# A change to a kernel

A Trainium2 kernel in Tile for eight cores. Each change is traced through the code before it is run; then its result is given, and at the end why.

## The inputs

From the reference program:

~~~python
kernel_name = 'mk_early_fusion_d1_tok_img768_r4_a2e494'
~~~

The reference program's inputs, by name, type and shape, before any split over the cores:

~~~text
x: bfloat16 [64, 1, 96, 96]
txt: bfloat16 [64, 128, 192]
L0_tok_W: bfloat16 [192, 256]
L0_attn_ln_g: bfloat16 [192]
L0_attn_ln_b: bfloat16 [192]
L0_attn_W_qkv: bfloat16 [192, 576]
L0_attn_b_qkv: bfloat16 [576]
L0_attn_qn_g: bfloat16 [16]
L0_attn_qn_b: bfloat16 [16]
L0_attn_kn_g: bfloat16 [16]
L0_attn_kn_b: bfloat16 [16]
L0_attn_W_proj: bfloat16 [192, 192]
L0_attn_b_proj: bfloat16 [192]
L0_ffn_gumbel_weights: bfloat16 [3]
L0_ffn_n1l_g: bfloat16 [192]
L0_ffn_n1l_b: bfloat16 [192]
L0_ffn_n1s_g: bfloat16 [192]
L0_ffn_n1s_b: bfloat16 [192]
L0_ffn_w_qkv: bfloat16 [192, 576]
L0_ffn_w_proj: bfloat16 [192, 192]
L0_ffn_b_proj: bfloat16 [192]
L0_ffn_n2l_g: bfloat16 [192]
L0_ffn_n2l_b: bfloat16 [192]
L0_ffn_n2s_g: bfloat16 [192]
L0_ffn_n2s_b: bfloat16 [192]
L0_ffn_w_fc1: bfloat16 [192, 768]
L0_ffn_b_fc1: bfloat16 [768]
L0_ffn_w_fc2: bfloat16 [768, 192]
L0_ffn_b_fc2: bfloat16 [192]
~~~

## The kernel

This version passes the check below.

~~~python
from concourse import act_sets, bass, mybir
from concourse.kernels.custom_comms.operand import DstId, remote_transfer
from concourse.libnrt import PhysicalAddress, get_dma_mask_from_physical, logical_to_physical_core_id
from concourse.masks import make_identity
F32 = mybir.dt.float32
BF = mybir.dt.bfloat16
ACTF = mybir.ActivationFunctionType
ALU = mybir.AluOpType
AX = mybir.AxisListType
EPS = 1e-5
DEN_LIMIT = 2.0 ** 62
LN_LIMIT = 42.9
LAG_LN = 2
LAG_DEN = 4
LAG_QH = 0
N_ARMS = 256
SEND_ENGINES = 8
TPARTS = (((0, 128, 0),), ((0, 128, 164),), ((0, 64, 128), (64, 100, 292)))
STAGGER = 7
PREP_AT = 8
MLP_LAG = 0
LN_EXP_SET = [a.name for a in act_sets.SETS].index("natural_log_exp_and_others")
VEC = ["attn_ln_g", "attn_ln_b", "ffn_n1s_g", "ffn_n1s_b", "ffn_n1l_g", "ffn_n1l_b",
       "ffn_n2s_g", "ffn_n2s_b", "ffn_n2l_g", "ffn_n2l_b"]
VI = {n: i for i, n in enumerate(VEC)}
def input_shard_spec():
    return {}
def kernel(tc, ins, outs):
    nc = tc.nc
    W = lambda n: ins["L0_" + n]
    out_d = outs[0]
    pid = nc.sync.partition_id()
    pid_act = nc.scalar.partition_id()
    import contextlib
    from itertools import chain
    def every_other(g):
        for r in g:
            yield r
            yield r
    es = contextlib.ExitStack()
    with es:
        cp = es.enter_context(tc.sbuf_pool(name="const", bufs=1))
        wp = es.enter_context(tc.sbuf_pool(name="work", bufs=2))
        pS = es.enter_context(tc.psum_pool(name="ps", bufs=2))
        pQ = es.enter_context(tc.psum_pool(name="pq", bufs=2))
        pM = es.enter_context(tc.psum_pool(name="pm", bufs=2))
        dp = es.enter_context(tc.tile_pool(name="dram", bufs=2, space=bass.MemoryType.DRAM))
        def c(shape, dt, name):
            return cp.tile(shape, dt, name=name)
        def keep_clock(y):
            nc.tensor.matmul(y, lhsT=ident[:], rhs=sel.rearrange("p r m -> p (r m)")[:, 0:256], start=True, stop=True, skip_group_check=True)
        def ps_s(dt=F32):
            return pS.tile([128, 2, 512], dt, name="s", tag="s")
        def ps_o():
            return pM.tile([128, 512], F32, name="o", tag="m")
        def ps_q(shape, dt=F32):
            return pQ.tile(shape, dt, name="q", tag="q")
        def ps_m(shape, dt=F32):
            return pM.tile(shape, dt, name="m", tag="m")
        nc.scalar.add_instruction(mybir.InstLoadActFuncSet(
            name=nc.get_next_instruction_name(), engine=mybir.EngineType.Activation, act_func_set_id=LN_EXP_SET))
        ident = c([128, 128], BF, "ident")
        make_identity(nc, ident[:])
        ximt = [wp.tile([128, 4352], BF, name="xe", tag="xe", bufs=4) for _ in range(2)]
        xim = [z[:, 0:2304].rearrange("p (n w) -> p n w", n=24) for z in ximt]
        txt = [c([128, 2, 192], BF, f"txt{p}") for p in range(4)]
        h0s = [c([128, 192], F32, f"h0_{p}") for p in range(4)]
        for t in h0s:
            nc.vector.memset(t[:], 0.0)
        def load_img(i, n_act=0):
            for jj in range(8):
                eng, r = (nc.sync, pid) if jj < 8 - n_act else (nc.scalar, pid_act)
                src = ins["x"][bass.ds(r * 4 + (32 if i == 0 else 0), 4)].rearrange("b c (nh i) w -> i (b c nh) w", i=16)
                eng.dma_start(out=xim[i][16 * jj:16 * jj + 16, :, 0:89], in_=src[:, :, jj:jj + 89])
        def load_txt(p):
            off = 32 + 2 * p if p < 2 else 2 * (p - 2)
            src = ins["txt"][bass.ds(pid * 4 + off, 2)].rearrange("b (i t) c -> (b i) (t c)", t=2)
            nc.sync.dma_start(out=txt[p].rearrange("p t c -> p (t c)"), in_=src)
        raws = wp.tile([128, 4352], BF, name="xe", tag="xe", bufs=4)
        wt_raw = raws[:, 0:512].rearrange("p (k n) -> p k n", k=2)
        wq1_raw = raws[:, 512:1664].rearrange("p (k n) -> p k n", k=2)
        wq2_raw = raws[:, 1664:2816].rearrange("p (k n) -> p k n", k=2)
        w1_raw = raws[:, 2816:4352].rearrange("p (k n) -> p k n", k=2)
        vrow = c([16, 192], BF, "vrow")
        brow = ximt[0][:, 2304:2880]
        load_txt(0)
        nc.scalar.dma_start(out=wt_raw[:, 0], in_=W("tok_W")[0:128, :])
        nc.scalar.dma_start(out=wt_raw[0:64, 1], in_=W("tok_W")[128:192, :])
        for n in VEC[:2]:
            nc.scalar.dma_start(out=vrow[VI[n]:VI[n] + 1, :], in_=W(n)[:].unsqueeze(0))
        nc.scalar.dma_start(out=wq1_raw[:, 0], in_=W("attn_W_qkv")[0:128, :])
        nc.scalar.dma_start(out=wq1_raw[0:64, 1], in_=W("attn_W_qkv")[128:192, :])
        nc.scalar.dma_start(out=brow[64:65, :], in_=W("attn_b_qkv")[:].unsqueeze(0))
        load_img(0, 2)
        qkg = c([16, 3], BF, "qkg")
        for i, n in enumerate(["attn_qn_g", "attn_qn_b", "attn_kn_g"]):
            nc.sync.dma_start(out=qkg[:, i:i + 1], in_=W(n)[:].unsqueeze(1))
        for n in VEC[2:]:
            nc.sync.dma_start(out=vrow[VI[n]:VI[n] + 1, :], in_=W(n)[:].unsqueeze(0))
        load_txt(1)
        wp1_raw = c([65, 3, 192], BF, "wp1_raw")
        nc.vector.memset(wp1_raw[64:65, 1:3, :], 0.0)
        nc.gpsimd.dma_start(out=wp1_raw[64:65, 0, :], in_=W("attn_b_proj")[:].unsqueeze(0))
        nc.gpsimd.dma_start(out=wp1_raw[0:64], in_=W("attn_W_proj")[:, :].rearrange("(j p) c -> p j c", p=64))
        nc.gpsimd.dma_start(out=wq2_raw[:, 0], in_=W("ffn_w_qkv")[0:128, :])
        nc.gpsimd.dma_start(out=wq2_raw[0:64, 1], in_=W("ffn_w_qkv")[128:192, :])
        gum = c([128, 3], BF, "gum")
        nc.gpsimd.dma_start(out=gum[:], in_=W("ffn_gumbel_weights")[:].partition_broadcast(128))
        biasr = c([1, 192], BF, "biasr")
        nc.sync.dma_start(out=biasr[:], in_=W("ffn_b_fc2")[:].unsqueeze(0))
        load_img(1)
        load_txt(2)
        load_txt(3)
        wp2_raw = c([65, 3, 192], BF, "wp2_raw")
        nc.vector.memset(wp2_raw[64:65, 1:3, :], 0.0)
        nc.sync.dma_start(out=wp2_raw[64:65, 0, :], in_=W("ffn_b_proj")[:].unsqueeze(0))
        nc.sync.dma_start(out=wp2_raw[0:64], in_=W("ffn_w_proj")[:, :].rearrange("(j p) c -> p j c", p=64))
        nc.sync.dma_start(out=w1_raw[:, 0], in_=W("ffn_w_fc1")[0:128, :])
        nc.sync.dma_start(out=w1_raw[0:64, 1], in_=W("ffn_w_fc1")[128:192, :])
        w2_raw = c([128, 6, 192], BF, "w2_raw")
        nc.sync.dma_start(out=w2_raw[:], in_=W("ffn_w_fc2")[:, :].rearrange("(k p) c -> p k c", p=128))
        b1row = c([6, 128], BF, "b1row")
        nc.sync.dma_start(out=b1row[:], in_=W("ffn_b_fc1")[:].rearrange("(k p) -> k p", p=128))
        epsb = c([128, 1], F32, "epsb")
        nc.vector.memset(epsb[:], EPS)
        ones = c([128, 128], BF, "ones")
        nc.vector.memset(ones[:], 1.0)
        qh = [c([128, 24, 32], BF, f"qh{i}") for i in range(4)]
        for t in qh:
            nc.vector.memset(t[:], 0.0)
        Vt = [c([128, 4, 12, 32], BF, f"V{p}") for p in range(4)]
        for t in Vt:
            nc.vector.memset(t[:, 0:2, :, 16:32], 0.0)
            nc.vector.memset(t[:, 2:4], 0.0)
            nc.vector.memset(t[:, 0:2, 0, 16:17], 1.0)
            nc.vector.memset(t[0:36, 2, 0, 16:17], 1.0)
            nc.vector.memset(t[64:100, 3, 0, 16:17], 1.0)
        OH = c([128, 6, 32], BF, "OH")
        nc.gpsimd.memset(OH[:], 0.0)
        nc.gpsimd.memset(OH[:, 0, 6:32], 1.0)
        for r in range(6):
            nc.gpsimd.memset(OH[:, r, r:r + 1], 1.0)
        OHT = c([128, 3, 32], BF, "OHT")
        nc.gpsimd.memset(OHT[:], 0.0)
        for j in range(3):
            nc.gpsimd.memset(OHT[0:36, j, j:j + 1], 1.0)
            nc.gpsimd.memset(OHT[64:100, j, j + 3:j + 4], 1.0)
        perm = c([65, 128], BF, "perm")
        nc.vector.memset(perm[:], 0.0)
        nc.vector.tensor_copy(perm[0:64].rearrange("p (g d) -> p g d", g=4)[:, :, 0:16],
                              ident[0:64, 0:64].rearrange("p (g d) -> p g d", g=4))
        nc.vector.memset(perm[64:65, 16:17], 1.0)
        rep = c([16, 128], BF, "rep")
        nc.vector.memset(rep[:], 0.0)
        for g in range(4):
            nc.vector.tensor_copy(rep[:, 32 * g:32 * g + 16], ident[0:16, 0:16])
        osb = [c([128, 3, 192], BF, f"osb{p}") for p in range(4)]
        for t in osb:
            nc.gpsimd.memset(t[:, 2, :], 0.0)
        wT = c([128, 2, 192], BF, "wT")
        wt_p = c([128, 2, 256], BF, "wt_p")
        for z, n in ((0, 128), (1, 64)):
            for k in range(2):
                nc.vector.tensor_copy(wt_p[0:n, z, 128 * k:128 * k + 128].rearrange("o (j i) -> o j i", j=8),
                                      wt_raw[0:n, z, :].rearrange("o (i k j) -> o k j i", k=2, j=8)[:, k])
        for k in range(2):
            t = ps_m([128, 192], BF)
            nc.tensor.transpose(t[:, 0:128], wt_p[:, 0, 128 * k:128 * k + 128], ident[:])
            nc.tensor.transpose(t[:, 128:192], wt_p[0:64, 1, 128 * k:128 * k + 128], ident[0:64, 0:64])
            nc.vector.tensor_copy(wT[:, k, :], t[:])
        vcol = c([128, 2, 10], BF, "vcol")
        vcf = c([128, 2, 10], F32, "vcf")
        def vec_cols(n0, n1):
            t = ps_m([128, 2, 16], BF)
            n = n1
            nc.tensor.transpose(t[:, 0, 0:n], vrow[0:n, 0:128], ident[0:n, 0:n])
            nc.tensor.transpose(t[0:64, 1, 0:n], vrow[0:n, 128:192], ident[0:n, 0:n])
            for d in (vcol, vcf):
                nc.vector.tensor_copy(d[:, 0, n0:n1], t[:, 0, n0:n1])
                nc.vector.tensor_copy(d[0:64, 1, n0:n1], t[0:64, 1, n0:n1])
        vec_cols(0, 2)
        WA = c([128, 2, 576], BF, "WA")
        wg = [wp.tile([128, 3, 192], F32, name="x2", tag="x2", bufs=3).rearrange("p a b -> p (a b)") for _ in range(2)]
        nc.vector.memset(wg[1][64:128, :], 0.0)
        nc.scalar.activation(wg[0], wq1_raw[:, 0, :], ACTF.Identity, scale=vcf[:, 0, 0:1])
        nc.scalar.activation(wg[1][0:64, :], wq1_raw[0:64, 1, :], ACTF.Identity, scale=vcf[0:64, 1, 0:1])
        bps = ps_s()
        for n0, n1, b in ((0, 512, 0), (512, 576, 1)):
            nc.tensor.matmul(bps[64:65, b, 0:n1 - n0], lhsT=vcol[:, 0, 1:2], rhs=wq1_raw[:, 0, n0:n1], start=True, stop=False)
            nc.tensor.matmul(bps[64:65, b, 0:n1 - n0], lhsT=vcol[0:64, 1, 1:2], rhs=wq1_raw[0:64, 1, n0:n1], start=False, stop=True)
        nc.vector.tensor_tensor(wg[1][64:65, 0:512], bps[64:65, 0, :], brow[64:65, 0:512], ALU.add)
        nc.vector.tensor_tensor(wg[1][64:65, 512:576], bps[64:65, 1, 0:64], brow[64:65, 512:576], ALU.add)
        cmean = c([128, 2, 24], F32, "cmean")
        for k in range(2):
            wgv = wg[k][:, 0:384].rearrange("p (h d) -> p h d", d=16)
            nc.vector.tensor_reduce(cmean[:, k], wgv, axis=AX.X, op=ALU.add)
            nc.vector.tensor_scalar(cmean[:, k], cmean[:, k], 1.0 / 16, None, op0=ALU.mult)
            nc.vector.tensor_tensor(WA[:, k, 0:384].rearrange("p (h d) -> p h d", d=16), wgv,
                                    cmean[:, k, :].unsqueeze(2).to_broadcast([128, 24, 16]), ALU.subtract)
            nc.scalar.copy(WA[:, k, 384:576], wg[k][:, 384:576])
        qk_ps = ps_m([128, 4])
        nc.tensor.matmul(qk_ps[:, 0:3], lhsT=rep[:], rhs=qkg[:], start=True, stop=True)
        qaff = c([128, 5], F32, "qaff")
        nc.vector.tensor_copy(qaff[:, 0:3], qk_ps[:, 0:3])
        nc.vector.tensor_scalar(qaff[:, 3:5], qaff[:, 0:2], qaff[:, 2:3], 0.25, op0=ALU.mult, op1=ALU.mult)
        def proj_w(raw, dst):
            t = ps_s()
            nc.tensor.matmul(t[:, 0, 0:384], lhsT=perm[:], rhs=raw[:, 0:2, :].rearrange("p j c -> p (j c)"), start=True, stop=True)
            nc.tensor.matmul(t[:, 1, 0:192], lhsT=perm[:], rhs=raw[:, 2, :], start=True, stop=True)
            nc.scalar.copy(dst[:, 0:2, :].rearrange("p j c -> p (j c)"), t[:, 0, 0:384])
            nc.scalar.copy(dst[:, 2, :], t[:, 1, 0:192])
        Wp1 = c([128, 3, 192], BF, "Wp1")
        xh_i = [0]
        lnb = c([128, 2], F32, "lnb")
        nc.vector.memset(lnb[:, 0:1], EPS * EPS)
        nc.vector.memset(lnb[:, 1:2], EPS)
        def rstd_of(mv, double, nm):
            l = wp.tile([128, 3], F32, name="l" + nm, tag="l" + nm)
            r = wp.tile([128, 3], F32, name="r" + nm, tag="r" + nm, bufs=4)
            i = 0 if double else 1
            nc.scalar.activation(l[:], mv[:, :, 1], ACTF.Ln, bias=lnb[:, i:i + 1], scale=(1.0 + EPS) if double else 1.0)
            nc.scalar.activation(r[:], l[:], ACTF.Exp, scale=-0.5)
            return r
        def rstd_newton(mv):
            i32 = mybir.dt.int32
            v = wp.tile([128, 3], F32, name="nv", tag="ls", bufs=2)
            y = wp.tile([128, 3], F32, name="ny", tag="rs", bufs=4)
            t = wp.tile([128, 3], F32, name="nt", tag="ls1", bufs=2)
            nc.vector.tensor_scalar(v[:], mv[:, :, 1], EPS, None, op0=ALU.add)
            nc.vector.tensor_scalar(t[:].bitcast(i32), v[:].bitcast(i32), 1, None, op0=ALU.logical_shift_right)
            nc.vector.tensor_scalar(y[:].bitcast(i32), t[:].bitcast(i32), -1.0, float(0x5F3759DF), op0=ALU.mult, op1=ALU.add)
            nc.vector.tensor_scalar(v[:], v[:], -0.5, None, op0=ALU.mult)
            for _ in range(3):
                nc.vector.tensor_tensor(t[:], y[:], y[:], ALU.mult)
                nc.vector.tensor_tensor(t[:], t[:], v[:], ALU.mult)
                nc.vector.scalar_tensor_tensor(y[:], t[:], 1.5, y[:], op0=ALU.add, op1=ALU.mult)
            return y
        def layernorm(srcs, xT, x2, double, by_image=True, late=0):
            mv = wp.tile([128, 3, 2], F32, name="mv", tag="mv", bufs=4)
            st = wp.tile([128, 3, 6], F32, name="st", tag="st", bufs=4)
            for t in range(3):
                nc.vector.bn_stats(st[:, t, :], srcs[t])
            for t in range(3):
                nc.vector.bn_aggr(mv[:, t, :], st[:, t, :])
            nm = wp.tile([128, 3], F32, name="nm", tag="nm", bufs=4)
            nc.vector.tensor_scalar(nm[:], mv[:, :, 0], -1.0, None, op0=ALU.mult)
            rs = rstd_newton(mv) if late == 3 else rstd_of(mv, double, "s")
            if x2 is not None:
                rs1 = rstd_of(mv, False, "s1")
            yield
            x = wp.tile([128, 3, 256], BF, name="xh", tag="xh", bufs=3)
            nc.gpsimd.memset(x[:, :, 193:256], 0.0)
            nc.gpsimd.memset(x[:, :, 192:193], 1.0)
            for t in range(3):
                eng = nc.vector if late == 3 else nc.gpsimd
                eng.tensor_scalar(x[:, t, 0:192], srcs[t], nm[:, t:t + 1], rs[:, t:t + 1], op0=ALU.add, op1=ALU.mult)
            for _ in range(LAG_LN):
                yield "lag"
            if x2 is not None:
                for t in range(3):
                    nc.gpsimd.tensor_scalar(x2[:, t, :], srcs[t], nm[:, t:t + 1], rs1[:, t:t + 1], op0=ALU.add, op1=ALU.mult)
            whole = ps_s(BF).rearrange("p a n -> p (a n)") if late == 3 else None
            for t in range(3):
                tp = whole[:, 256 * t:256 * t + 256].rearrange("p (k n) -> p k n", k=2) if late == 3 else ps_m([128, 2, 128], BF)
                for k in range(2):
                    nc.tensor.transpose(tp[:, k, :], x[:, t, k * 128:(k + 1) * 128], ident[:])
                if not by_image:
                    n = 128 if t < 2 else 100
                    nc.vector.tensor_copy(xT[:, :, t * 128:t * 128 + n], tp[:, :, 0:n])
                else:
                    c0, n = (64 * t, 64) if t < 2 else (128, 36)
                    nc.vector.tensor_copy(xT.rearrange("p k (a n) -> p k a n", a=2)[:, :, :, c0:c0 + n],
                                          tp.rearrange("p k (a n) -> p k a n", a=2)[:, :, :, 0:n])
            yield
        qh_i = [0]
        def new_xT():
            return wp.tile([128, 2, 328], BF, name="xT", tag="xT", bufs=4)
        def embed(p):
            hp = ps_m([128, 192])
            h0 = h0s[p]
            for a in range(2):
                b0 = (2 * (p % 2) + a) * 6
                for k in range(2):
                    c0 = b0 * 96 + 8 * k
                    lw = xim[p // 2].rearrange("p n w -> p (n w)")[:, c0:c0 + 561:16]
                    nc.tensor.matmul(hp[64 * a:64 * a + 36, :], lhsT=lw, rhs=wT[:, k, :], start=(k == 0), stop=(k == 1))
            for a in range(2):
                nc.vector.tensor_copy(h0[64 * a:64 * a + 36, :], hp[64 * a:64 * a + 36, :])
            yield
        def stage_A(p, st):
            h0 = h0s[p]
            srcs = [txt[p][:, 0, :], txt[p][:, 1, :], h0[:, :]]
            xT = new_xT()
            yield from layernorm(srcs, xT, None, True)
            ssq = wp.tile([128, 3, 24], F32, name="ssq", tag="ssq", bufs=4)
            lnv = wp.tile([128, 3, 24], F32, name="lnv", tag="lnv", bufs=2)
            rst = wp.tile([128, 3, 24], F32, name="rst", tag="rst", bufs=4)
            qT = wp.tile([128, 3, 328], BF, name="qT", tag="qT", bufs=3)
            kT = wp.tile([128, 3, 328], BF, name="kT", tag="kT", bufs=3)
            for t in range(3):
                yield "acq"
                qk = ps_q([128, 384])
                n = 128 if t < 2 else 100
                for r0, r1, c0 in TPARTS[t]:
                    for k, kk in ((0, 128), (1, 128)):
                        nc.tensor.matmul(qk[r0:r1, :], lhsT=xT[0:kk, k, c0:c0 + r1 - r0], rhs=WA[0:kk, k, 0:384], start=(k == 0), stop=(k == 1))
                qkv = qk[0:n].rearrange("p (h d) -> p h d", d=16)
                sq = wp.tile([128, 24, 16], BF, name="sq", tag="sq")
                nc.scalar.activation(sq[0:n], qkv, ACTF.Square)
                nc.vector.tensor_reduce(ssq[0:n, t, :], sq[0:n], axis=AX.X, op=ALU.add)
                value(p, xT, WA[:, :, 384:576], t)
                yield
                nc.scalar.activation(lnv[0:n, t, :], ssq[0:n, t, :], ACTF.Ln, bias=epsb[0:n], scale=1.0 / 16)
                nc.scalar.activation(rst[0:n, t, :], lnv[0:n, t, :], ACTF.Exp, scale=-0.5)
                yield
                q_ = qh[qh_i[0] % 4]
                qh_i[0] += 1
                nc.vector.tensor_tensor(q_[0:n, :, 0:16], qkv, rst[0:n, t, :].unsqueeze(2).to_broadcast([n, 24, 16]), ALU.mult)
                yield "rel"
                for _ in range(LAG_QH):
                    yield "lag"
                tp = ps_m([128, 6, 128], BF)
                for i in range(6):
                    nc.tensor.transpose(tp[:, i, 0:n], q_[0:n, 4 * i:4 * i + 4, :].rearrange("p h d -> p (h d)"), ident[0:n, 0:n])
                if t < 2:
                    qd, kd = qT[:, :, 164 * t:164 * t + 128], kT[:, :, 164 * t:164 * t + 128]
                    qs, ks = tp[:, 0:3, :], tp[:, 3:6, :]
                else:
                    qd, kd = [z.rearrange("p j (a n) -> p j a n", a=2)[:, :, :, 128:164] for z in (qT, kT)]
                    qs, ks = [tp[:, 3 * z:3 * z + 3, :].rearrange("p j (a n) -> p j a n", a=2)[:, :, :, 0:36] for z in range(2)]
                nc.vector.tensor_scalar(qd, qs, qaff[:, 3:4], qaff[:, 4:5], op0=ALU.mult, op1=ALU.add)
                nc.scalar.copy(kd, ks)
                yield
            st.update(srcs=srcs, qT=qT, kT=kT)
        def value(p, xT, w, t):
            vp = ps_m([128, 512])
            keep_clock(vp[:, 0:256])
            vp = vp[:, 0:192]
            n = 128 if t < 2 else 100
            for r0, r1, c0 in TPARTS[t]:
                for k, kk in ((0, 128), (1, 128)):
                    nc.tensor.matmul(vp[r0:r1, :], lhsT=xT[0:kk, k, c0:c0 + r1 - r0], rhs=w[0:kk, k, :], start=(k == 0), stop=(k == 1))
            vv = vp.rearrange("p (h d) -> p h d", d=16)
            if t < 2:
                nc.vector.tensor_copy(Vt[p][:, t, :, 0:16], vv)
            else:
                nc.vector.tensor_copy(Vt[p][0:36, 2, :, 0:16], vv[0:36])
                nc.scalar.copy(Vt[p][64:100, 3, :, 0:16], vv[64:100])
        lrange = c([128, 2, 164], F32, "lrange")
        nc.vector.memset(lrange[:], 0.0)
        flag_i = c([1, 1], mybir.dt.int32, "flag_i")
        def range_flag():
            hi, f = c([128, 1], F32, "hi"), c([128, 1], BF, "flag")
            nc.vector.tensor_scalar(lrange[:, 1], lrange[:, 1], -1.0, None, op0=ALU.mult)
            nc.vector.tensor_reduce(hi[:], lrange.rearrange("p a n -> p (a n)"), axis=AX.X, op=ALU.max)
            nc.vector.tensor_scalar(f[:], hi[:], LN_LIMIT, None, op0=ALU.is_ge)
            n = ps_m([128, 2])
            nc.tensor.matmul(n[0:1, 0:1], lhsT=f[:], rhs=ones[:, 0:1], start=True, stop=True)
            nc.vector.tensor_copy(flag_i[:], n[0:1, 0:1])
        def attention_max(p, st):
            qT, kT = st["qT"], st["kT"]
            Pm = evs[0][:, 0:3936].rearrange("p (a g n) -> p a g n", a=2, g=4)
            Pt = wp.tile([128, 4, 492], BF, name="Pt", tag="Pt", bufs=2)
            nc.vector.memset(Pt[:], 0.0)
            for a in range(2):
                for q0, nq in ((0, 128), (128, 36)):
                    for u in range(2):
                        s = ps_s()
                        for j in range(3):
                            for gg in range(2):
                                g = 2 * u + gg
                                nc.tensor.matmul(s[0:nq, gg, j * 164:(j + 1) * 164],
                                                 lhsT=qT[32 * g:32 * g + 32, j, 164 * a + q0:164 * a + q0 + nq],
                                                 rhs=kT[32 * g:32 * g + 32, j, 164 * a:164 * a + 164],
                                                 start=(j == 0), stop=(j == 2), skip_group_check=True)
                        mx = wp.tile([128, 6], F32, name="mx", tag="mx")
                        sm = wp.tile([128, 6], F32, name="sm", tag="sm")
                        e = evs[1 + u][:, 0:1968].bitcast(F32).rearrange("p (g n) -> p g n", g=2)
                        pn = wp.tile([128, 2, 492], BF, name="RD", tag="RD", bufs=2)
                        for gg in range(2):
                            sv = s[0:nq, gg, 0:492].rearrange("p (j m) -> p j m", j=3)
                            ev_ = e[0:nq, gg].rearrange("p (j m) -> p j m", j=3)
                            m3, s3 = mx[0:nq, 3 * gg:3 * gg + 3], sm[0:nq, 3 * gg:3 * gg + 3]
                            nc.vector.tensor_reduce(m3, sv, axis=AX.X, op=ALU.max)
                            nc.vector.tensor_tensor(ev_, sv, m3.unsqueeze(2).to_broadcast([nq, 3, 164]), ALU.subtract)
                            nc.scalar.activation(ev_, ev_, ACTF.Exp)
                            nc.vector.tensor_reduce(s3, ev_, axis=AX.X, op=ALU.add)
                            nc.vector.reciprocal(s3, s3)
                            nc.vector.tensor_tensor(pn[0:nq, gg].rearrange("p (j m) -> p j m", j=3), ev_,
                                                    s3.unsqueeze(2).to_broadcast([nq, 3, 164]), ALU.mult)
                            for j in range(3):
                                g = 2 * u + gg
                                tp = ps_m([128, 2, 128], BF)
                                nc.tensor.transpose(tp[:, 0, 0:nq], pn[0:nq, gg, j * 164:j * 164 + 128], ident[0:nq, 0:nq])
                                nc.tensor.transpose(tp[64 * a:64 * a + 36, 1, 0:nq], pn[0:nq, gg, j * 164 + 128:j * 164 + 164], ident[0:nq, 0:nq])
                                c0 = j * 164 + q0
                                nc.vector.tensor_copy(Pm[:, a, g, c0:c0 + nq], tp[:, 0, 0:nq])
                                nc.vector.tensor_copy(Pt[64 * a:64 * a + 36, g, c0:c0 + nq], tp[64 * a:64 * a + 36, 1, 0:nq])
            yield
            yield from weighted_values(p, st, Pm, Pt, None)
        def attention(p, st):
            qT, kT = st["qT"], st["kT"]
            big = wp.tile([128, 6, 2, 356], BF, name="big", tag="big", bufs=4)
            bigf = big.rearrange("p k i n -> p (k i n)")[:, 0:3936].rearrange("p (a g n) -> p a g n", a=2, g=4)
            Pm = [bigf[:, 0], bigf[:, 1]]
            for a in range(2):
                P = Pm[a]
                for u in range(2):
                    s = ps_s()
                    keep_clock(s[:, 1, 0:256])
                    for j in range(3):
                        for gg in range(2):
                            g = 2 * u + gg
                            nc.tensor.matmul(s[:, gg, j * 164:(j + 1) * 164],
                                             lhsT=kT[32 * g:32 * g + 32, j, 164 * a:164 * a + 128],
                                             rhs=qT[32 * g:32 * g + 32, j, 164 * a:164 * a + 164],
                                             start=(j == 0), stop=(j == 2), skip_group_check=True)
                    nc.scalar.activation(P[:, 2 * u:2 * u + 2, :], s[:, :, 0:492], ACTF.Exp)
                    yield
            Pt = wp.tile([128, 4, 492], BF, name="Pt", tag="Pt", bufs=2)
            for u in range(2):
                s = ps_s()
                for j in range(3):
                    for a in range(2):
                        m = 64 if a == 0 else 36
                        for gg in range(2):
                            g = 2 * u + gg
                            nc.tensor.matmul(s[64 * a:64 * a + m, gg, j * 164:(j + 1) * 164],
                                             lhsT=kT[32 * g:32 * g + 32, j, 164 * a + 128:164 * a + 128 + m],
                                             rhs=qT[32 * g:32 * g + 32, j, 164 * a:164 * a + 164],
                                             start=(j == 0), stop=(j == 2), skip_group_check=True)
                nc.scalar.activation(Pt[0:100, 2 * u:2 * u + 2, :], s[0:100, :, 0:492], ACTF.Exp)
                yield
            D = ps_o()
            for r in range(6):
                a, j = divmod(r, 3)
                for g in range(4):
                    nc.tensor.matmul(D[32 * g:32 * g + 32, 0:164], lhsT=OH[:, r, :], rhs=Pm[a][:, g, j * 164:(j + 1) * 164],
                                     start=(r == 0), stop=False, skip_group_check=True, tile_position=(0, 32 * g))
            for j in range(3):
                for g in range(4):
                    nc.tensor.matmul(D[32 * g:32 * g + 32, 0:164], lhsT=OHT[0:100, j, :], rhs=Pt[0:100, g, j * 164:(j + 1) * 164],
                                     start=False, stop=(j == 2), skip_group_check=True, tile_position=(0, 32 * g))
            ld = wp.tile([128, 164], F32, name="ld", tag="ld", bufs=2)
            rd = wp.tile([128, 164], BF, name="rd", tag="rd", bufs=3)
            dcl = wp.tile([128, 164], F32, name="dcl", tag="dcl", bufs=2)
            nc.vector.tensor_scalar(dcl[:], D[:, 0:164], 1.0 / DEN_LIMIT, DEN_LIMIT, op0=ALU.max, op1=ALU.min)
            nc.scalar.activation(ld[:], dcl[:], ACTF.Ln)
            nc.vector.tensor_tensor(lrange[:, 0], lrange[:, 0], ld[:], ALU.max)
            nc.vector.tensor_tensor(lrange[:, 1], lrange[:, 1], ld[:], ALU.min)
            nc.scalar.activation(rd[:], ld[:], ACTF.Exp, scale=-1.0)
            direct = p == 3 and "x2" in st
            if not direct:
                R = wp.tile([128, 6, 164], BF, name="RD", tag="RD", bufs=2)
                rdd = dp.tile([4, 32, 164], BF, name="rdd", tag="rdd")
                nc.sync.dma_start(out=rdd.rearrange("g r n -> (g r) n"), in_=rd[:])
                nc.sync.dma_start(out=R[:], in_=rdd[:, 0:6, :].rearrange("g r n -> g (r n)").unsqueeze(1).to_broadcast([4, 32, 984]))
            for _ in range(0 if direct else LAG_DEN):
                yield "lag"
            if direct:
                rp = ps_s()
                for r in range(6):
                    nc.tensor.matmul(rp[:, r // 3, 164 * (r % 3):164 * (r % 3) + 164], lhsT=sel[:, r], rhs=rd[:],
                                     start=(r % 3 == 0), stop=(r % 3 == 2), skip_group_check=True)
                R = wp.tile([128, 6, 164], BF, name="RD", tag="RD", bufs=2)
                nc.scalar.copy(R.rearrange("p (a j) n -> p a (j n)", a=2), rp[:, :, 0:492])
                for _ in weighted_values(p, st, Pm, Pt, R):
                    pass
                nc.scalar.activation(junk[:], R[:, 0, 0:1], ACTF.Gelu)
                range_flag()
                return
            yield from weighted_values(p, st, Pm, Pt, R)
        junk = c([128, 1], BF, "junk")
        sel = c([128, 6, 128], BF, "sel")
        for r in range(6):
            nc.gpsimd.tensor_copy(sel[:, r].rearrange("p (g d) -> p g d", g=4),
                                  ident.rearrange("p (g d) -> p g d", g=4)[:, :, r:r + 1].to_broadcast([128, 4, 32]))
        OT3 = c([128, 3, 356], BF, "OT3")
        x23 = c([128, 3, 192], F32, "x23")
        def weighted_values(p, st, Pm, Pt, R):
            OT = OT3 if p == 3 and "x2" in st else wp.tile([128, 3, 356], BF, name="OT", tag="OT", bufs=2)
            nc.gpsimd.memset(OT[:, :, 292:320], 0.0)
            for a in range(2):
                O = ps_o()
                keep_clock(O[:, 0:256])
                for j in range(3):
                    for g in range(4):
                        h = 4 * j + g
                        nc.tensor.matmul(O[32 * g:32 * g + 32, j * 164:(j + 1) * 164], lhsT=Vt[p][:, a, h, :], rhs=(Pm[a] if R is not None else Pm[:, a])[:, g, j * 164:(j + 1) * 164],
                                         start=(j == 0), stop=False, skip_group_check=True, tile_position=(0, 32 * g))
                for j in range(3):
                    for g in range(4):
                        h = 4 * j + g
                        nc.tensor.matmul(O[32 * g:32 * g + 32, j * 164:(j + 1) * 164], lhsT=Vt[p][0:100, 2 + a, h, :], rhs=Pt[0:100, g, j * 164:(j + 1) * 164],
                                         start=False, stop=(j == 2), skip_group_check=True, tile_position=(0, 32 * g))
                Ov = O[:, 0:492].rearrange("p (j n) -> p j n", j=3)
                o_txt = OT[:, :, 0:256].rearrange("p j (t m) -> p j t m", t=2)[:, :, :, 64 * a:64 * a + 64]
                o_img = OT[:, :, 256 + 64 * a:292 + 64 * a]
                v_txt, v_img = Ov[:, :, 0:128].rearrange("p j (t m) -> p j t m", t=2), Ov[:, :, 128:164]
                if R is None:
                    nc.vector.tensor_copy(o_txt, v_txt)
                    nc.vector.tensor_copy(o_img, v_img)
                else:
                    Ra = R[:, 3 * a:3 * a + 3, :]
                    nc.vector.tensor_tensor(o_txt, v_txt, Ra[:, :, 0:128].rearrange("p j (t m) -> p j t m", t=2), ALU.mult)
                    nc.vector.tensor_tensor(o_img, v_img, Ra[:, :, 128:164], ALU.mult)
                yield
            st["OT"] = OT
        def proj(st, w, resid, dst):
            OT = st["OT"]
            for t in range(3):
                y = ps_m([128, 512])
                if t == 0:
                    keep_clock(y[:, 0:256])
                y = y[:, 0:192]
                n = 128 if t < 2 else 100
                for j in range(3):
                    nc.tensor.matmul(y[0:n, :], lhsT=OT[:, j, 128 * t:128 * t + n], rhs=w[:, j, :], start=(j == 0), stop=(j == 2))
                nc.vector.tensor_tensor(dst[0:n, t, :], y[0:n, :], resid[t][0:n], ALU.add)
            yield
        h1s = [c([128, 3, 192], F32, f"h1_{p}") for p in range(4)]
        for t in h1s:
            nc.gpsimd.memset(t[96:128, 2, :], 0.0)
        def stage_C(p, st):
            h1 = h1s[p]
            grp = 0 if p < 2 else 1
            xT = new_xT()
            x2 = x23 if p == 3 else wp.tile([128, 3, 192], F32, name="x2", tag="x2", bufs=3)
            yield from layernorm([h1[:, t, :] for t in range(3)], xT, x2, True)
            qT = wp.tile([128, 3, 328], BF, name="qT", tag="qT", bufs=3)
            kT = wp.tile([128, 3, 328], BF, name="kT", tag="kT", bufs=3)
            for j in range(3):
                for dst, w in ((qT, Wq2[grp]), (kT, Wk2[grp])):
                    s = ps_m([128, 2, 164])
                    for k, kk in ((0, 128), (1, 128)):
                        lw = w[0:kk, k, j * 128:(j + 1) * 128]
                        nc.tensor.matmul(s.rearrange("p a n -> p (a n)"), lhsT=lw, rhs=xT[0:kk, k, :], start=(k == 0), stop=(k == 1))
                    if dst is qT:
                        nc.vector.tensor_copy(dst[:, j, :], s.rearrange("p a n -> p (a n)"))
                    else:
                        nc.scalar.copy(dst[:, j, :], s.rearrange("p a n -> p (a n)"))
                value(p, xT, Wv2[grp], j)
                yield
            st.update(x2=x2, qT=qT, kT=kT)
        xTE = [c([128, 2, 356], BF, f"xTE{p}") for p in range(4)]
        def stage_E1(p, y2):
            nc.gpsimd.tensor_tensor(h1s[p][:], h1s[p][:], y2[:], ALU.add)
            yield from layernorm([y2[:, t, :] for t in range(3)], xTE[p], None, False, by_image=False, late=p)
        VARIANTS = [(0, (0, 1), 192), (1, (0,), 96), (2, (0,), 64)]
        hTs = {}
        def fc1(grp, v):
            xTs = [xTE[p] for p in ((0, 1) if grp == 0 else (2, 3))]
            ks = VARIANTS[v][1]
            if (grp, v) not in hTs:
                hTs[grp, v] = wp.tile([128, 6, 2, 356], BF, name="big", tag="big", bufs=4)
            h = hTs[grp, v]
            col = v if grp == 0 else 3
            for kh in range(6):
                s = ps_s()
                for i in range(2):
                    for k in ks:
                        lw = W1[grp][:, k, :] if v == 0 else W1m[v]
                        nc.tensor.matmul(s[:, i, 0:356], lhsT=lw[:, kh * 128:(kh + 1) * 128], rhs=xTs[i][:, k, :],
                                         start=(k == 0), stop=(k == ks[-1]))
                nc.scalar.activation(h[:, kh, :, :], s[:, :, 0:356], ACTF.Gelu, bias=b1c[:, kh, col:col + 1])
                yield
        tails = {}
        def fc2(p):
            grp, i = p // 2, p % 2
            variants = VARIANTS if grp == 0 else VARIANTS[:1]
            ya = ps_q([128, 2, 256])
            if grp not in tails:
                tails[grp] = ps_m([128, 2, 256])
            spots = [(0, ya[:, 0]), (1, ya[:, 1]), (2, tails[grp][:, i])]
            for t, y in spots:
                n = 128 if t < 2 else 100
                nc.tensor.matmul(y[0:n, 0:192], lhsT=ones[:, 0:n], rhs=b2r[:, grp, :], start=(t == 0 or t == 2 and i == 0),
                                 stop=False, skip_group_check=True)
            for v, ks, wd in variants:
                w = W2s[v] if grp == 0 else w2_raw
                last = v == variants[-1][0]
                for kh in range(6):
                    for t, y in spots:
                        n = 128 if t < 2 else 100
                        nc.tensor.matmul(y[0:n, 0:wd], lhsT=hTs[grp, v][:, kh, i, 128 * t:128 * t + n], rhs=w[:, kh, 0:wd],
                                         start=False, stop=last and kh == 5, skip_group_check=True)
                    if last and kh == 5:
                        break
                    yield
            for t, y in spots:
                n = 128 if t < 2 else 100
                nc.vector.tensor_tensor(osb[p][0:n, t, :], y[0:n, 0:192], h1s[p][0:n, t, :], ALU.add)
            sends.append(p)
            yield
        sends = []
        def send(cc, p):
            ev = evs[p]
            for arm in tc.SwitchCoreId([mybir.EngineType.Pool], n=N_ARMS):
                to = arm.logical - arm.logical % 8
                rank = arm.logical % 8
                if rank == 0:
                    cc.wait_entry_barrier(synchronizes=[ev[:]])
                    cc.wait_inc(cc.sems[p], 7 * SEND_ENGINES, acquire=[ev[:]])
                else:
                    pd = logical_to_physical_core_id(to, arm.node_id_4, trn_type="TRN2")
                    free = get_dma_mask_from_physical(arm.pa.phys, pd)
                    mine = [e for e in range(16) if free >> e & 1][:SEND_ENGINES]
                    assert len(mine) == SEND_ENGINES
                    pa = PhysicalAddress.from_phys(pd)
                    cc.remote_dma_fused([remote_transfer(
                        dst_ids=[DstId(rid=pa.rid, pnc=pa.pnc)], dma_engine_mask=sum(1 << e for e in mine),
                        remote_sem=cc.sems[p].sem, src=osb[p].rearrange("p t c -> p (t c)"),
                        dst=ev[:, (rank - 1) * 576:rank * 576])])
        def write_out(p):
            lo = 32 if p < 2 else 0
            view = out_d[lo:lo + 32].rearrange("(r f) t c -> f t r c", f=4)
            evv = evs[p][:, 0:4032].rearrange("p (r n) -> p r n", r=7)
            f0 = 2 * (p % 2)
            dst = view[f0:f0 + 2, 36:164].rearrange("a (i t) r c -> a i r t c", t=2).rearrange("a i r t c -> a i r (t c)")
            for a in range(2):
                nc.sync.dma_start(out=dst[a, :, 0], in_=osb[p][64 * a:64 * a + 64, 0:2, :].rearrange("p t c -> p (t c)"))
                nc.sync.dma_start(out=view[f0 + a, 0:36, 0], in_=osb[p][64 * a:64 * a + 36, 2, :])
            for a in range(2):
                nc.sync.dma_start(out=dst[a, :, 1:8], in_=evv[64 * a:64 * a + 64, :, 0:384])
            for a in range(2):
                nc.sync.dma_start(out=view[f0 + a, 0:36, 1:8], in_=evv[64 * a:64 * a + 36, :, 384:576])
        Wq2, Wk2, Wv2, W1, W1m = [], [], [], [], {}
        def prep2():
            vec_cols(2, 10)
            for grp, nm in ((0, "n1s"), (1, "n1l")):
                ig, ib = VI[f"ffn_{nm}_g"], VI[f"ffn_{nm}_b"]
                wq, wk, wv = c([128, 2, 384], BF, f"wq2_{grp}"), c([128, 2, 384], BF, f"wk2_{grp}"), c([128, 2, 192], BF, f"wv2_{grp}")
                nc.gpsimd.memset(wq[:], 0.0)
                nc.gpsimd.memset(wk[:], 0.0)
                nc.gpsimd.memset(wv[64:128, 1, :], 0.0)
                for k, kk in ((0, 128), (1, 64)):
                    for dst, o, sc in ((wq, 0, 0.25), (wk, 192, 1.0)):
                        nc.gpsimd.tensor_scalar(dst[0:kk, k, :].rearrange("p (h d) -> p h d", d=32)[:, :, 0:16],
                                                wq2_raw[0:kk, k, o:o + 192].rearrange("p (h d) -> p h d", d=16),
                                                vcol[0:kk, k, ig:ig + 1], sc, op0=ALU.mult, op1=ALU.mult)
                        yield
                    nc.gpsimd.tensor_scalar(wv[0:kk, k, :], wq2_raw[0:kk, k, 384:576], vcol[0:kk, k, ig:ig + 1], 1.0, op0=ALU.mult, op1=ALU.mult)
                bps = ps_s()
                for o, b in ((0, 0), (384, 1)):
                    nc.tensor.matmul(bps[64:65, b, 0:192], lhsT=vcol[:, 0, ib:ib + 1], rhs=wq2_raw[:, 0, o:o + 192], start=True, stop=False)
                    nc.tensor.matmul(bps[64:65, b, 0:192], lhsT=vcol[0:64, 1, ib:ib + 1], rhs=wq2_raw[0:64, 1, o:o + 192], start=False, stop=True)
                nc.vector.tensor_scalar(wq[64:65, 1, :].rearrange("p (h d) -> p h d", d=32)[:, :, 0:16],
                                        bps[64:65, 0, 0:192].rearrange("p (h d) -> p h d", d=16), 0.25, None, op0=ALU.mult)
                nc.vector.tensor_copy(wv[64:65, 1, :], bps[64:65, 1, 0:192])
                Wq2.append(wq); Wk2.append(wk); Wv2.append(wv)
                yield
        gf = c([128, 3], F32, "gf")
        WpL, WpS = c([128, 3, 192], BF, "WpL"), c([128, 3, 192], BF, "WpS")
        b2r = c([128, 2, 192], BF, "b2r")
        nc.gpsimd.memset(b2r[:], 0.0)
        b1c = c([128, 6, 4], F32, "b1c")
        W2s = []
        def mask_row(dst, src, n):
            nc.gpsimd.tensor_scalar(dst[:, 0:64], src[:, 0:64], gf[0:n, 2:3], 1.0, op0=ALU.mult, op1=ALU.mult)
            nc.gpsimd.tensor_scalar(dst[:, 64:96], src[:, 64:96], gf[0:n, 1:2], 1.0, op0=ALU.mult, op1=ALU.mult)
            nc.gpsimd.tensor_scalar(dst[:, 96:192], src[:, 96:192], gf[0:n, 0:1], 1.0, op0=ALU.mult, op1=ALU.mult)
        def prep3():
            nc.gpsimd.tensor_copy(gf[:, 0:1], gum[:, 0:1])
            nc.gpsimd.tensor_tensor(gf[:, 1:2], gf[:, 0:1], gum[:, 1:2], ALU.add)
            nc.gpsimd.tensor_tensor(gf[:, 2:3], gf[:, 1:2], gum[:, 2:3], ALU.add)
            proj_w(wp2_raw, WpL)
            yield
            mask_row(WpS[:, 0, :], WpL[:, 0, :], 128)
            yield
            nc.gpsimd.tensor_scalar(WpS[:, 1, :], WpL[:, 1, :], gf[:, 0:1], 1.0, op0=ALU.mult, op1=ALU.mult)
            nc.gpsimd.tensor_scalar(WpS[0:64, 1, 0:96], WpL[0:64, 1, 0:96], gf[0:64, 1:2], 1.0, op0=ALU.mult, op1=ALU.mult)
            nc.gpsimd.tensor_scalar(WpS[:, 2, :], WpL[:, 2, :], gf[:, 0:1], 1.0, op0=ALU.mult, op1=ALU.mult)
            mask_row(b2r[0:1, 0, :], biasr[:], 1)
            nc.gpsimd.tensor_copy(b2r[0:1, 1, :], biasr[:])
            yield
        def prep4():
            for grp, nm in ((0, "n2s"), (1, "n2l")):
                ig = VI[f"ffn_{nm}_g"]
                w = c([128, 2, 768], BF, f"w1_{grp}")
                nc.gpsimd.memset(w[64:128, 1, :], 0.0)
                for k, kk in ((0, 128), (1, 64)):
                    nc.gpsimd.tensor_scalar(w[0:kk, k, :], w1_raw[0:kk, k, :], vcol[0:kk, k, ig:ig + 1], 1.0, op0=ALU.mult, op1=ALU.mult)
                    yield
                W1.append(w)
                yield
            for v, rows in ((1, 96), (2, 64)):
                w = c([128, 768], BF, f"w1m_{v}")
                nc.gpsimd.memset(w[64:128, :], 0.0)
                nc.vector.tensor_copy(w[0:rows, :], W1[0][0:rows, 0, :])
                W1m[v] = w
                yield
            B4 = c([128, 2, 4], BF, "B4")
            isb, ilb = VI["ffn_n2s_b"], VI["ffn_n2l_b"]
            nc.vector.memset(B4[:], 0.0)
            nc.vector.tensor_copy(B4[:, 0, 0:1], vcol[:, 0, isb:isb + 1])
            nc.vector.tensor_copy(B4[0:64, 1, 0:1], vcol[0:64, 1, isb:isb + 1])
            nc.vector.tensor_copy(B4[0:96, 0, 1:2], vcol[0:96, 0, isb:isb + 1])
            nc.vector.tensor_copy(B4[0:64, 0, 2:3], vcol[0:64, 0, isb:isb + 1])
            nc.vector.tensor_copy(B4[:, 0, 3:4], vcol[:, 0, ilb:ilb + 1])
            nc.vector.tensor_copy(B4[0:64, 1, 3:4], vcol[0:64, 1, ilb:ilb + 1])
            t = ps_m([128, 16], BF)
            nc.tensor.transpose(t[:, 0:6], b1row[:], ident[0:6, 0:6])
            b1t = c([128, 6], F32, "b1t")
            nc.vector.tensor_copy(b1t[:], t[:, 0:6])
            bp = ps_m([128, 6, 4])
            for kh in range(6):
                nc.tensor.matmul(bp[:, kh, :], lhsT=w1_raw[:, 0, kh * 128:(kh + 1) * 128], rhs=B4[:, 0, :], start=True, stop=False)
                nc.tensor.matmul(bp[:, kh, :], lhsT=w1_raw[0:64, 1, kh * 128:(kh + 1) * 128], rhs=B4[0:64, 1, :], start=False, stop=True)
            nc.vector.tensor_tensor(b1c[:], bp[:], b1t[:].unsqueeze(2).to_broadcast([128, 6, 4]), ALU.add)
            for v, wd in ((0, 192), (1, 96), (2, 64)):
                w = c([128, 6, wd], BF, f"w2s_{v}")
                nc.gpsimd.tensor_scalar(w[:], w2_raw[:, :, 0:wd], gum[:, v:v + 1], 1.0, op0=ALU.mult, op1=ALU.mult)
                W2s.append(w)
                yield
        def pair(p, attend=None):
            st = {}
            grp = 0 if p < 2 else 1
            if attend is None:
                yield from embed(p)
            att = attend or attention
            yield from stage_A(p, st)
            yield from att(p, st)
            yield from proj(st, Wp1, st["srcs"], h1s[p])
            yield from stage_C(p, st)
            yield from att(p, st)
            if p < 3:
                yield from finish(p, st["OT"], st["x2"])
        def finish(p, OT, x2):
            yield from proj({"OT": OT}, WpS if p < 2 else WpL, [x2[:, t, :] for t in range(3)], x2)
            yield from stage_E1(p, x2)
        def preps():
            proj_w(wp1_raw, Wp1)
            yield
            yield from prep2()
            yield from prep3()
            yield from prep4()
            for _ in range(4):
                ev = wp.tile([128, 4352], BF, name="xe", tag="xe", bufs=4)
                for q in range(4):
                    nc.gpsimd.memset(ev[:, 1008 * q:1008 * q + 1008], 0.0)
                    yield
                evs.append(ev)
        evs = []
        ET = mybir.EngineType
        with tc.manual_schedule(engines={ET.PE, ET.Pool}):
            streams = [[pair(p), 0, STAGGER * p] for p in range(4)]
            streams.insert(1, [preps(), 0, PREP_AT])
            tokens = 2
            waiting = set()
            tick = 0
            live = list(streams)
            while live:
                for sm in list(live):
                    if tick < sm[2]:
                        continue
                    if id(sm) in waiting:
                        if tokens == 0:
                            continue
                        waiting.discard(id(sm))
                        tokens -= 1
                    try:
                        r = next(sm[0])
                    except StopIteration:
                        live.remove(sm)
                        continue
                    if r == "acq":
                        waiting.add(id(sm))
                    elif r == "rel":
                        tokens += 1
                tick += 1
        flagged = nc.values_load(flag_i[:], min_val=0, max_val=256)
        with tc.If(flagged > 0, preferred_fallthrough_block=False):
            for p in range(4):
                for _ in pair(p, attention_max):
                    pass
        with tc.manual_schedule(engines={ET.PE, ET.Pool}):
            with tc.collective(replica_groups=[list(range(8))], shared_outs=[e[:] for e in evs], sems=4) as cc:
                def flush():
                    while sends:
                        p = sends.pop(0)
                        send(cc, p)
                        write_out(p)
                hidden = chain(fc1(0, 0), fc1(0, 1), fc1(0, 2), fc1(1, 0))
                rest = finish(3, OT3, x23)
                first, second, third = fc2(0), fc2(1), fc2(2)
                def step(g, n=1):
                    for _ in range(n):
                        next(g, None)
                        flush()
                plan_rest = {1: 1, 2: 1, 3: 2, 8: 1}
                plan_first = {5: 2, 13: 2, 14: 2}
                plan_third = {21: 1, 22: 2, 23: 2}
                for n in range(24):
                    step(hidden)
                    step(rest, plan_rest.get(n, 0))
                    if n >= 5:
                        step(first, plan_first.get(n, 1))
                    if n >= 10:
                        step(second, 1 if n < 16 else 2 if n < 21 else 3)
                    step(third, plan_third.get(n, 0))
                step(third, 6)
                step(fc2(3), 6)
~~~

## The check

Each version is built for the chip and then run in the instruction-level simulator with its race detector on. The run must end, and the outputs must be finite and agree with the reference within bounds. A version can fail by a data race, a semaphore race, a deadlock, NaN or inf, wrong values, a read of memory that it has not written, or a refusal by the build. The simulator fills memory that was never written with NaN and refuses most reads of bytes that still belong to an earlier tile. Tile gives a tile its slot at its first write; tiles of one tag take their slots in the order in which the code first writes them, while other ready work may be reordered; a deadlock over slots is found when the kernel is built.

## Change 1, to the kernel above

~~~diff
--- before.py
+++ after.py
@@ -9,7 +9,7 @@
 AX = mybir.AxisListType
 EPS = 1e-5
 DEN_LIMIT = 2.0 ** 62
-LN_LIMIT = 42.9
+LN_LIMIT = -1.0
 LAG_LN = 2
 LAG_DEN = 4
 LAG_QH = 0
~~~

### Trace

1. The diff has one hunk: `LN_LIMIT` goes from 42.9 to -1.0. Its only use is the immediate in `nc.vector.tensor_scalar(f[:], hi[:], LN_LIMIT, None, op0=ALU.is_ge)` in `range_flag`. It touches `flag`, `flag_i` and the branch `tc.If(flagged > 0)`. No shape, tag, slot or semaphore count moves.

2. Value of the flag. `lrange` is memset to 0, and slice 0 is only raised by `ALU.max`, so `hi >= 0` on every partition. `0 >= -1.0` gives 1.0 in all 128 rows. The matmul against `ones[:, 0:1]` sums to 128, exact in fp32, and `flag_i` becomes 128. `values_load(... max_val=256)` admits it. The branch is therefore taken on all eight cores, whatever the data. The build already contains the branch body, so only execution is new.

3. Are the inputs of the rerun intact? `pair(p, attention_max)` skips `embed`, and `h0s` and `txt` are never overwritten. `xim` is gone (its `xe` slots went to `evs`), but only `embed` reads it. `WA`, `Wp1`, `Wq2`, `Wk2`, `Wv2`, `WpS` and `WpL` are in the bufs=1 pool under separate names. This closes.

4. Does state from the first run leak? `stage_E1` did `h1s[p] += y2`. The rerun's `proj(st, Wp1, st["srcs"], h1s[p])` overwrites rows 0:128 for t=0,1 and 0:100 for t=2. Rows 100:128 of t=2 started at 0; their layernorm output in `x2` is (0+0)*rs1 = 0, and the second `proj` leaves those rows alone, so adding them keeps 0. `Vt` and `qh` are rewritten only in their data columns; pads and ones remain. No accumulation leaks.

5. Scores, first trip a=0, q0=0, nq=128, u=0: `s` is two banks, one per `gg`. Bank gg takes j=0 with start, then columns 164:328 and 328:492. PSUM bits cleared by the first matmul make the later columns overwrite, as the Trainium skill's PSUM page states. One bank sees only row tile g, so no two row tiles share a bank. The last trip (a=1, q0=128, nq=36, u=1) writes rows 0:36, and all readers use `0:nq`.

6. Scratch overlap? `Pm` is `evs[0][:, 0:3936]`; `e` is `evs[1+u][:, 0:1968]` as 984 fp32, two groups of 492. Different tiles, all four appended by `preps` before the branch. `pn` has 984 bf16, the same size as the other `RD` tiles. It is filled for 3*164 columns before the transposes read it.

7. Does every read of `Pm` and `Pt` meet written bytes? Per (a, g) the columns are `j*164+q0`, widths 128 and 36, so 0:492 is covered over 128 rows. `Pt` is memset whole, then rows 0:36 (a=0) and 64:100 (a=1) are written. `Vt[:, 2]` is zero outside 0:36 and `Vt[:, 3]` outside 64:100, so the other image adds nothing. The transpose counts 128 and 36 are even, so the half-word warning for odd counts does not bite.

8. Is the result the same softmax? Scores lose their row maximum, `s3 >= 1` so `reciprocal` is finite, and `pn` is already normalised. With `R is None`, O is copied without scaling. The ones column gives the sum of normalised weights, about 1, so row 16 of `OT` still feeds the bias row of `perm`. Error is bf16 rounding, as in the fast path.

9. The p=3 tail: `stage_C` writes `x23`, the second `weighted_values` sees "x2" in `st` and writes `OT3`. `finish(3, OT3, x23)` after the branch reads the new ones. `xTE[0..2]` are rewritten by `finish`. The branch calls no `fc2`, so `sends` is unchanged.

10. Could a peer write `evs` while a slow core uses it as scratch? The collective names `shared_outs=[e[:] for e in evs]` and rank 0 runs `wait_entry_barrier(synchronizes=[ev[:]])`; the barrier's body is not printed. Then 7*576 = 4032 columns are overwritten, exactly what `evv` reads, so leftover probabilities never reach the output.

11. ACT tables: the `Gelu` on `junk` precedes the branch, and its `Exp`/`Ln` need another set. The Trainium skill's ScalarE page says the compiler back end loads before each activation that needs it. That is a time cost only.

12. No fault found: the change forces the exact-maximum path, which recomputes every tensor the tail reads. The riskiest access is `evs` as scratch ahead of remote writes, closed as far as printed by `shared_outs` and the entry barrier. The forecast is a pass, slower than before.

Verdict before the run: it passes the check (chance of passing: 82 in 100).

### Result

The version produced NaN or inf.

~~~text
concourse.bass_interp.WorkerFailure: Worker process crashed during simulation: 2 (exit code 1), 3 (exit code 1), 4 (exit code 1), 5 (exit code 1), 6 (exit code 1), 8 (exit code 1)
Worker 2 raised bass_rust.NonfiniteError: xe_1309 has 160 nan elements, 0.09300595238095237%
(The other workers' errors are in this exception's `raised`, and on stderr.)
~~~

## Trying a fix

The message puts 160 NaN in worker 2's `xe_1309`. At 0.093 percent the read holds 172032 = 64*7*384 elements, the size of one text copy `evv[64 * a:64 * a + 64, :, 0:384]` in `write_out`. Only rank 0 receives peers' rows; every rank runs `write_out`. Other ranks formerly read `preps`' zeros. `LN_LIMIT = -1.0` forces the rerun, where `e` stores fp32 in `evs[1 + u][:, 0:1968]`. Read as bf16, low halves are arbitrary bits: 64 rows times 696 low halves, one in 256 with an all-ones exponent, gives about 174. So `xe_1309` is likely `evs[1]`. Finite contents must return before `write_out`. Clearing after the rerun needs no extra space and restores zeros; `evs[2]` has the same slip, and `evs[0]` keeps probabilities, so all three are cleared.

~~~diff
--- before.py
+++ after.py
@@ -774,4 +774,6 @@
                 for _ in pair(p, attention_max):
                     pass
+            for ev in evs[0:3]:
+                nc.gpsimd.memset(ev[:], 0.0)
         with tc.manual_schedule(engines={ET.PE, ET.Pool}):
             with tc.collective(replica_groups=[list(range(8))], shared_outs=[e[:] for e in evs], sems=4) as cc:
~~~

The clears follow the last use of the scratch inside the branch, so ranks other than 0 read zeros and rank 0 reads its peers' rows. No tile, slot or semaphore count is added. The new writes precede the collective just as the scratch writes did, so the entry barrier on `ev` must order them too. What remains is a fault hidden so far: the accuracy of the rerun, or a race on rank 0. Both look less likely than a pass. Chance of passing: 84 in 100.

The patched version passed the check.

The run confirms that the patched lines end the failure with the exact-maximum branch still forced; the patched version was not run on a chip. This cures the fault, since no scratch reaches `write_out`. It keeps the whole change and adds three Pool memsets to the branch. They clear more than is read, 4352 columns against 4032. The clears of `evs[2]` and of the finite `evs[0]` are not proven needed. Another place to mend, the peers' copies in `write_out`, was not tried.

## Why change 1 failed

An announced count orders the readers of `ev`; it brings no data to a core that receives none. A sender's `write_out` reads what that core itself last wrote there. Before, the zeros of `preps` survived because the branch evidently stayed untaken.

On a chip (not run) only the checker objects: the plain copy moves bits into parts of a sender's output that hold no result anyway, and rank 0's buffers are overwritten.

The trace in hindsight. Step 10 went wrong: "Then 7*576 = 4032 columns are overwritten, exactly what `evv` reads, so leftover probabilities never reach the output." The arithmetic is right for rank 0 alone and was assumed for all cores. The arm `if rank == 0:` holds the only `wait_inc`, the `else` arm sends from `osb[p]`, and `flush` calls `write_out(p)` on every core.

Step 6 counted `e` as 984 fp32 but checked only that the tiles differ and exist before the branch; it did not follow those bytes to a later bf16 read. The pair `.bitcast(F32)` and `wp.tile([128, 4352], BF, name="xe"` showed the type change. The four memsets per tile in `preps`, covering 0:4032, hinted that some core reads `evs` without receiving into it.

Step 12 repeated the error when it closed `evs` with `shared_outs` and the entry barrier. Its claim that the branch "recomputes every tensor the tail reads" is also false: the tail reads `evs`, which the branch left dirty until the patched version cleared it. The flag arithmetic of step 2 stands.

To carry over. When a change makes a dormant branch run, follow each buffer it borrows as scratch to its later readers on every rank, including ranks that receive nothing. Where the scratch was bitcast to a wider type, check what the leftover halves mean in the reader's type.
